# A change to a kernel

A Trainium2 kernel in raw Bass. Each change is traced through the code before it is run; then its result is given, and at the end why.

## The inputs

From the reference program:

~~~python
kernel_name = 'mk_cond_resid_d4_seqx_r8_717b29'
~~~

The reference program's inputs, by name, type and shape:

~~~text
x: float32 [32, 32, 512]
itok_B_0_15: int32 [32]
itok_B_0_2: int32 [32]
itok_B_3_7: int32 [32]
itok_Bx16_0_63: int32 [32, 16]
itok_B_207_1644: int32 [32]
L0_cond_weights: float32 [16, 32, 32]
L1_cond_W: float32 [512, 512]
L1_cond_lora_A: float32 [5, 512, 32]
L1_cond_lora_B_w: float32 [512, 32]
L2_cond_weight: float32 [8, 512, 512]
L3_cond_Wq: float32 [4096, 512]
L3_cond_Wk: float32 [1024, 512]
L3_cond_Wv: float32 [1024, 512]
L3_cond_Wo: float32 [512, 4096]
L3_cond_q_norm_w: float32 [128]
L3_cond_k_norm_w: float32 [128]
L3_cond_k_cache: float32 [64, 32, 8, 128]
L3_cond_v_cache: float32 [64, 32, 8, 128]
~~~

## The kernel

This version passes the check below. Parts that the changes do not touch are left out, as marked.

~~~python
from contextlib import ExitStack
import concourse.bass as bass
import numpy as np
from concourse import mybir
F32 = mybir.dt.float32
F32R = mybir.dt.float32r
I32 = mybir.dt.int32
ALU = mybir.AluOpType
ACT = mybir.ActivationFunctionType
AX_X = mybir.AxisListType.X
P = 128
BANK = 512
B, S, H = 32, 32, 512
TOK = B * S
TT = TOK // P
BT = P // S
KC = H // P
# ... lines 18 to 20 left out
NE = 8
D, HQ, HK = 128, 32, 8
REP = HQ // HK
QW = REP * D
WE = QW + 2 * D
QK = QW + D
PAGES, PS, NPP = 64, 32, 16
L = NPP * PS
KEYS = L + S
NCH = L // P
# ... lines 31 to 37 stand in the diff
HALF = D // 2
MASKED = 1e30
# ... lines 40 to 42 left out
IN_RANGE = "the block table holds numbers of pages"
PI_IN = float(np.nextafter(np.float32(np.pi), np.float32(0.0)))
def f32(ap):
    return ap.bitcast(F32)
# ... lines 47 to 54 stand in the diff
        return self.ctx.enter_context(self.nc.semaphore(f"{self.prefix}_{name}"))
def three_pass(pe, out, w_hi, w_lo, x_hi, x_lo, first, last):
# ... lines 57 to 63 stand in the diff
        w0 = room[:, 3 * TT * P:].rearrange("p (t c) -> p t c", t=TT)
        low_t = room[:, 0:TT * P].rearrange("p (t c) -> p t c", t=TT)
        bw_t = room[:, TT * P:TT * P + H]
        idx = m.sb("idx", [1, 2, B], I32)
# ... lines 68 to 73 left out
        bw_n = m.sb("bw_n", [R, H])
        lab_i = m.sb("lab_i", [P, B], I32)
        lab = m.sb("lab", [P, TT])
# ... lines 77 to 83 stand in the diff
        picked = [[w2a[:, r, b] for b in range(BT)] for r in range(2)]
        picked.append([x[:, i * H:(i + 1) * H] for x in spare for i in range(2)])
# ... lines 86 to 166 left out
        def load_w0(eng, engine, part):
            eng.wait_ge(idx_in, 32)
            eng.wait_ge(w0_zero, 1)
            tiles = W0_TILES[part]
            for b, s in enumerate(states(engine, tiles), tiles[0] * BT):
                t, r = b // BT, slice((b % BT) * S, (b % BT + 1) * S)
                eng.dma_start(w0[r, t, r], inp["L0_cond_weights"][bass.ds(s, 1)].rearrange("a c d -> (a c) d")).then_inc(w0_in[part], 16)
        with nc.Block() as block:
            @block.sync
            def _(sp):
# ... lines 177 to 187 left out
                for e in range(NE):
                    sp.dma_start(w2t[:, e], inp["w2_t"][e].rearrange("(k p) o -> p k o", p=P)).then_inc(w2_in, 16)
# ... lines 190 to 195 left out
                sp.dma_start(len_i[:], inp["itok_B_207_1644"].partition_broadcast(P)).then_inc(rope_in, 16)
                for t in range(TT):
                    sp.wait_ge(x_new, 2 * TT + t + 1)
                    sp.dma_start(x3_d[t], x[:, t, :]).then_inc(x3_out, 16)
                sp.wait_ge(x3_out, 16 * TT)
                sp.wait_ge(w_in, 16)
            @block.gpsimd
            def _(pool):
                g = nc.gpsimd
                g.memset(w0, 0.0).then_inc(w0_zero, 1)
                g.memset(ident[:], 0.0).then_inc(ident_made, 1)
# ... lines 207 to 219 left out
                def table(i, half, values, weights):
# ... lines 221 to 228 left out
            def _(pe):
                def end(u, ins):
# ... lines 231 to 284 left out
            def _(act):
                load_w0(act, mybir.EngineType.Activation, 0)
                def pick(g):
# ... lines 288 to 290 left out
                    for b in BY_ACT[k]:
                        act.activation(picked[g % SLOTS][b], adapter_rows(t, b, k, adapter), ACT.Copy).then_inc(picked_act, 1)
                for i, u in enumerate(uses):
# ... lines 294 to 298 left out
                    if u in split_no:
# ... lines 300 to 302 left out
                        act.activation(xT_hi[:, :, j * P:(j + 1) * P], bank[:].rearrange("p (k t) -> p k t", k=KC),
                                       ACT.Copy).then_inc(split_hi, 1)
                    elif kind == "low" and j < KC:
                        if j == 0:
                            act.wait_ge(w1_in, 16)
                        act.activation(w1_hi[:, j, :], w1n[:, j, :], ACT.Copy).then_inc(w1_hi_done, 1)
                    elif kind == "L1" and j == TT - 3:
                        adapter = adapters(mybir.EngineType.Activation)
                        act.wait_ge(w2_in, 16 * NE)
                        for g in range(SLOTS):
                            pick(g)
                    elif kind == "x2T":
# ... lines 315 to 319 left out
                        act.activation(x2t[j % 2], bank[:].rearrange("p (k t) -> p k t", k=KC), ACT.Copy).then_inc(x2_turned, 1)
# ... lines 321 to 324 left out
            def _(dve):
# ... lines 326 to 375 left out
                for i, u in enumerate(uses):
# ... lines 377 to 385 left out
                    if u == ("L1", TT - 1):
                        adapter = adapters(mybir.EngineType.DVE)
                        dve.wait_ge(w2_in, 16 * NE)
# ... lines 389 to 426 left out
def pages_of(nc, table, b, first, count, engine):
    return nc.values_load_multi_w_load_instructions(table[0:1, bass.ds(b * NPP + first, count)], engines=[engine],
                                                    min_val=0, max_val=PAGES - 1,
                                                    skip_runtime_bounds_check_because=IN_RANGE)[1]
def load_new_keys(eng, q_d, k_d, b, q, tile, sem):
# ... lines 432 to 440 stand in the diff
    eng.dma_start(tile[r, j // PPT, :], v_pages[bass.ds(page, 1)].rearrange("a s c -> (a s) c")).then_inc(sem, 16)
# ... lines 442 to 457 stand in the diff
        power = m.sb("power", [P, REP + 1])
        floor = m.sb("floor", [P, REP + 1])
        qst = [m.sb(f"qst{i}", [P, BT, ST]) for i in range(2)]
        vst = [m.sb(f"vst{i}", [P, D]) for i in range(4)]
        ps = [m.psum(f"ps{i}", [P, 2 * BANK]) for i in range(2)]
        pt = m.psum("pt", [P, 2 * BANK])
        w_in = [w_in0, m.sem("w_in1")]
# ... lines 465 to 475 left out
        turned = m.sem("turned")
# ... lines 477 to 481 left out
        UNROLL = 2 * TT
# ... lines 483 to 492 left out
        with nc.Block() as block:
            @block.sync
            def _(sp):
                sp.sem_inc(stage_free, 2)
                load_head(sp, inp, 1, wn[1][:], w_in[1])
                sp.dma_start(table[:], inp["itok_Bx16_0_63"].rearrange("(a b) j -> a (b j)", a=1)).then_inc(ids_in, 16)
                sp.wait_ge(ids_in, 16)
                def body(it, j, tail):
                    n, c, t, slot = it * UNROLL + j, it * 2 + j // TT, j % TT, j // TT
# ... lines 502 to 513 left out
                    sp.dma_start(v_d[tile, bass.ds(c, 1), :, :].rearrange("b a s d -> (b a) s d"), vst[j % 4][:]).then_inc(stored, 16)
                    if last_head:
                        for i in VALUES_IN[t]:
                            load_value_page(sp, inp, vc0, i, pages0[i], v_in0)
                        for i in KEYS_IN[t]:
                            load_key_page(sp, inp, kT0, i, pages0[i], kq_in0)
                    sp.wait_ge(stored, (n + 1) * 48)
# ... lines 521 to 527 stand in the diff
            @block.tensor
            def _(pe):
                def multiply(j):
                    t, slot = j % TT, j // TT % 2
# ... lines 532 to 540 left out
                def body(it, j, tail):
                    n, c, t, slot = it * UNROLL + j, it * 2 + j // TT, j % TT, j // TT
# ... lines 543 to 550 left out
                    for h in range(REP + 1):
                        o = pt[:, h * P:(h + 1) * P]
                        last = pe.transpose(o, qn[j % 2][:, h * P:(h + 1) * P], ident[:])
                    last.then_inc(turned, 1)
                loop(pe, body)
# ... lines 556 to 561 stand in the diff
                def squares(j, n):
                    act.wait_ge(mm_done, n + 1)
                    if not isinstance(n, int) or n >= 2:
                        act.wait_ge(reduced, n - 1)
                    act.activation(sq[j % 2][:, 0:QW], ps[j % 2][:, 0:QW], ACT.Square).then_inc(q_squared, 1)
                    act.wait_ge(k_roped, n + 1)
                    act.activation(sq[j % 2][:, QW:QK], ps[j % 2][:, QW:QK], ACT.Square).then_inc(squared, 1)
                    if not isinstance(n, int) or n >= 4:
                        act.wait_ge(stage_free, n - 1)
                    act.activation(vst[j % 4][:], ps[j % 2][:, QK:WE], ACT.Copy).then_inc(v_staged, 1)
                squares(0, 0)
                squares(1, 1)
                def body(it, j, tail):
                    n, c, t, slot = it * UNROLL + j, it * 2 + j // TT, j % TT, j // TT
                    if split_at(t, tail and slot == 1):
                        if t == 0:
                            act.wait_ge(w_in[1 - slot], (it + 1 + slot) * 16)
                        k = SPLIT_AT[t]
                        act.activation(wt_hi[1 - slot][:, k, :], wn[1 - slot][:, k, :], ACT.Copy).then_inc(w_hi_done, 1)
                    if not (tail and j >= UNROLL - 2):
                        squares(j + 2, n + 2)
                    act.wait_ge(turned, n + 1)
# ... lines 584 to 587 left out
                    act.activation(qst[j % 2][:, :, QS:ST], k_src, ACT.Copy).then_inc(q_staged, 1)
                loop(act, body)
            @block.vector
            def _(dve):
# ... lines 592 to 598 left out
                def rope(j, n):
# ... lines 600 to 610 left out
                    v.tensor_tensor(tb[s][:, QW + HALF:QK], k[:, lo], sn_k[:, t, hi], ALU.mult).then_inc(k_roped, 1)
# ... lines 612 to 616 left out
                    v.tensor_reduce(ss[s][:], sq[s][:].rearrange("p (h d) -> p h d", h=REP + 1), AX_X, ALU.add).then_inc(reduced, 1)
                rope(0, 0)
                rope(1, 1)
                def body(it, j, tail):
                    n, c, t, slot = it * UNROLL + j, it * 2 + j // TT, j % TT, j // TT
# ... lines 622 to 628 left out
            def _(pool):
                g = nc.gpsimd
                g.memset(power[:], -0.5)
                g.memset(floor[:], D * EPS).then_inc(pool_step, 1)
                pool.wait_ge(pool_step, 1)
                def body(it, j, tail):
                    n, s = it * UNROLL + j, j % 2
                    pool.wait_ge(roped, n + 1)
                    g.tensor_tensor(ta[s][:], ta[s][:], tb[s][:], ALU.add).then_inc(pool_step, 1)
# ... lines 638 to 645 left out
                    g.tensor_tensor(rows(qn), rows(ta), r, ALU.mult).then_inc(normed, 1)
                loop(pool, body)
SL = 8
# ... lines 649 to 660 stand in the diff
        KA, KB = PA * PS, (PG - PA) * PS
        PAD = 2 * KA
        kT = [kT0, m.sb("kT1", [P, PG, HK, PS])]
        k_hi = [m.sb(f"k_hi{i}", [P, PG, PS], F32R) for i in range(SPLITS)]
# ... lines 665 to 667 left out
        vc = [vc0, m.sb("vc1", [P, NCH, HK * D])]
        q = [q0, m.sb("q1", [P, HK, QS])]
        vd = [m.sb(f"vd{i}", [P, HK // GROUP, D]) for i in range(2)]
# ... lines 671 to 686 stand in the diff
        lens_ready = m.sem("lens_ready")
        kq_in = [kq_in0, m.sem("kq_in1")]
        v_in = [v_in0, m.sem("v_in1")]
        k_hi_done = m.sem("k_hi_done")
# ... lines 691 to 697 stand in the diff
        may_reduce = m.sem("may_reduce")
        scored = m.sem("scored")
# ... lines 700 to 702 left out
        turned = m.sem("turned")
        new_turned = m.sem("new_turned")
# ... lines 705 to 710 left out
        gathered = m.sem("gathered")
        valued = m.sem("valued")
        o_staged = m.sem("o_staged")
        o_stored = [m.sem(f"o_stored{i}") for i in range(2)]
# ... lines 715 to 718 left out
            return (j // GROUP * (GROUP + 1) + GROUP) % 2
        def load_keys(eng, b, slot, pages):
# ... lines 721 to 744 stand in the diff
                        if not tail:
# ... lines 746 to 757 stand in the diff
                for half in range(2):
# ... lines 759 to 767 stand in the diff
                g.iota(key_no[:, 0:L], pattern=[[1, L]], base=0, channel_multiplier=0,
# ... lines 769 to 795 stand in the diff
                for j in range(UNROLL):
                    body(B // 2 - 1, j, False, True)
            @block.tensor
            def _(pe):
                def scores(j, n, group):
                    i, x = j % 2, j % SPLITS
                    qh, ql = (a[j // GROUP % 2][:, j % GROUP, :] for a in (q_hi, q_lo))
                    if j % GROUP == 0:
                        pe.wait_ge(q_split, (group + 1) * GROUP)
                    pe.wait_ge(k_split, n + 1)
                    three_pass(pe, ps[i][:, 0, 0:KA], qh, ql, k_hi[x][:, 0:PA, :], k_lo[x][:, 0:PA, :], True, True)
# ... lines 807 to 818 stand in the diff
                    pe.transpose(bank[:, P:2 * P], inv[:, half * P:(half + 1) * P], ident[:]).then_inc(inv_turned, 1)
                def values(j, n):
                    s, h = j // HK % 2, j % HK
                    cols = slice(h * D, (h + 1) * D)
# ... lines 823 to 826 left out
                def new_values(j, group):
                    s, g = j // HK % 2, j // GROUP % 2
                    pe.wait_ge(new_kept, group + 1)
                    pe.matmul(po[g][:], vd[s][:, g, :], pnT[g][:].rearrange("p h q -> p (h q)"), start=False,
                              stop=True).then_inc(valued, GROUP)
# ... lines 832 to 839 left out
                def body(it, j, tail):
                    n = it * UNROLL + j
                    b = it * 2 + j // HK
                    group = it * (UNROLL // GROUP) + j // GROUP
                    late = tail and j + 2 >= UNROLL
# ... lines 845 to 852 stand in the diff
                        scores(j + AHEAD, n + AHEAD, group + 1)
                    if j % GROUP == GROUP - 2:
# ... lines 855 to 860 left out
                    if not late:
# ... lines 862 to 865 left out
                        elif x % GROUP == 1:
                            pe.wait_ge(new_kept, group + 1)
# ... lines 868 to 873 left out
                for j in range(UNROLL):
                    body(B // 2 - 1, j, True)
            @block.vector
            def _(dve):
                v = nc.vector
                for i in range(2):
                    v.memset(ps[i][:, 1, KB:KA], 0.0).then_inc(padded, 1)
                v.tensor_copy(lens[:], len_i[:]).then_inc(lens_ready, 1)
# ... lines 882 to 888 stand in the diff
                    v.tensor_scalar(mask[slot][:], key_no[:], lens[:, bass.ds(b, 1)], MASKED, ALU.is_ge, ALU.mult).then_inc(masked, 1)
                def q_part(g, it):
                    s, h = g * GROUP // HK % 2, g * GROUP % HK
                    return q[s][:, h:h + GROUP, :], q_hi[g % 2], q_lo[g % 2]
                def split_q_hi(g, it, group):
# ... lines 894 to 900 stand in the diff
                    dve.wait_ge(q_hi_done, group + 1)
                    src, hi, lo = q_part(g, it)
                    v.tensor_tensor(lo[:], src, f32(hi[:]), ALU.subtract).then_inc(q_split, GROUP)
                def minimum(j, n, b):
# ... lines 905 to 917 stand in the diff
                    v.reciprocal(inv[:, bass.ds(b * HK, HK)], total[s][:]).then_inc(inverted, 1)
                def keep(j, n):
                    dve.wait_ge(turned, n + 1)
# ... lines 921 to 930 left out
                minimum(1, 1, 0)
# ... lines 932 to 940 stand in the diff
                        keep(j + 1, n + 1)
                    if not (tail and g >= UNROLL // GROUP):
                        if j % GROUP == 0:
# ... lines 944 to 956 stand in the diff
                for j in range(UNROLL):
                    body(B // 2 - 1, j, True)
# ... lines 959 to 973 stand in the diff
                    for h in range(GROUP):
                        r = slice(h * S, (h + 1) * S)
                        a = act.activation(pnT[j // GROUP % 2][r, h, :], pt[new_bank_of(j)][r, 0:P], ACT.Copy)
                    a.then_inc(new_kept, 1)
                def keep_inv(half, j):
                    act.wait_ge(inv_turned, half + 1)
                    act.activation(invT[:, half, :], pt[new_bank_of(j)][:, P:2 * P], ACT.Copy).then_inc(inv_kept, 1)
                def split_k(j, n, it):
# ... lines 982 to 1022 stand in the diff
    UNROLL = 2 * Q
    CS = CH // SL
# ... lines 1025 to 1030 stand in the diff
        o_hi = [m.sb(f"o_hi{i}", [P, CQ, P], F32R) for i in range(2)]
        o_lo = [m.sb(f"o_lo{i}", [P, CQ, P], F32R) for i in range(2)]
        inv = [room_b[:, i * BT * CQ * S:(i + 1) * BT * CQ * S].rearrange("p (b x) -> p b x", b=BT) for i in range(2)]
        x3, y = ([room[:, (2 * a + i) * H:(2 * a + i + 1) * H] for i in range(2)] for a in range(2))
        py = [m.psum(f"py{i}", [P, BANK]) for i in range(2)]
# ... lines 1036 to 1046 left out
        with nc.Block() as block:
            @block.sync
            def _(sp):
                def load_o(it, i):
# ... lines 1051 to 1053 left out
                    scale = inv_d[bass.ds(t * BT, BT), q * CQ * S:(q + 1) * CQ * S]
                    sp.dma_start(inv[s], scale.partition_broadcast(P)).then_inc(inv_in[s], 16)
                    if q == 0:
# ... lines 1057 to 1062 stand in the diff
                    load_wo(sp, inp, s, wn[s % 2], w_in[s % 2])
                    if s == 3:
                        load_o(0, 1)
                def store(t, s):
                    sp.wait_ge(summed, t + 1)
                    sp.dma_start(out_d[bass.ds(t, 1)].rearrange("a p h -> (a p) h"), y[s]).then_inc(stored[s], 16)
# ... lines 1069 to 1088 left out
            def _(pe):
# ... lines 1090 to 1107 left out
            def _(act):
                def split_w(q):
                    for c in range(q * CQ, (q + 1) * CQ, WG):
                        s = c // CS
                        act.wait_ge(w_in[s % 2], 16 * (s // 2 + 1))
                        act.activation(wt_hi[:, c:c + WG, :], wn[s % 2][:, c % CS:c % CS + WG, :], ACT.Copy).then_inc(w_hi, 1)
                def body(it, i):
# ... lines 1115 to 1120 left out
                    act.activation(dst, src, ACT.Copy).then_inc(o_hi_done, 1)
# ... lines 1122 to 1129 left out
            def _(pool):
# ... lines 1131 to 1140 left out
            def _(dve):
# ... lines 1142 to 1175 left out
def program(nc, inp, out):
    x3_d = nc.dram_tensor("x3_scratch", [TT, P, H], F32).ap()
    q_d = nc.dram_tensor("q_scratch", [B, HK, D, QS], F32).ap()
    k_d = nc.dram_tensor("k_scratch", [B, D, HK * S], F32).ap()
    v_d = nc.dram_tensor("v_scratch", [B, HK, S, D], F32).ap()
    o_d = nc.dram_tensor("o_scratch", [B, D, HK * P], F32).ap()
    inv_d = nc.dram_tensor("inv_scratch", [B * HK, P], F32).ap()
    with ExitStack() as ctx:
        m = Bench(nc, ctx, "all")
        ident = m.sb("ident", [P, P])
        room_a = m.sb("room_a", [P, PG * HK * PS])
# ... lines 1187 to 1209 stand in the diff
          "L3_cond_Wo", "L3_cond_q_norm_w", "L3_cond_k_norm_w", "L3_cond_k_cache", "L3_cond_v_cache"]
def inverse_frequencies():
    return (np.float32(1.0) / np.power(np.float32(THETA), np.arange(0, D, 2, dtype=np.float32) / np.float32(D))).astype(np.float32)
def laid_out(inputs):
    a = {n: np.asarray(inputs[n]) for n in INPUTS}
    heads = lambda n: a[n].reshape(HK, -1, H)
    rows = np.concatenate([heads("L3_cond_Wq"), heads("L3_cond_Wk"), heads("L3_cond_Wv")], axis=1)
    for n in ("L3_cond_Wq", "L3_cond_Wk", "L3_cond_Wv"):
# ... lines 1218 to 1224 stand in the diff
    a["w2_t"] = a.pop("L2_cond_weight").transpose(0, 2, 1)
    a["rope_inv_freq"] = inverse_frequencies()
# ... lines 1227 to 1238 left out
~~~

## The check

Each version is built for the chip and then run in the instruction-level simulator with its race detector on. The run must end, and the outputs must be finite and agree with the reference within bounds. A version can fail by a data race, a semaphore race, a deadlock, NaN or inf, wrong values, a read of memory that it has not written, or a refusal by the build. The simulator fills memory that was never written with NaN and refuses most reads of bytes that still belong to an earlier tile.

## Change 1, to the kernel above

~~~diff
--- before.py
+++ after.py
@@ -31,7 +31,8 @@
 PPT = P // PS
 QS = REP * S
 PG = NPP + 1
-POOL_PAGES = 6
+EARLY_PAGES = 44
+COPIES = {"dve": range(0, 6), "act": range(6, 11), "pool": range(11, 16)}
 ST = QS + S
 THETA, EPS = 10000.0, 1e-6
 SCALE = float(1.0 / np.sqrt(D))
@@ -47,8 +48,8 @@
 class Bench:
     def __init__(self, nc, ctx, prefix):
         self.nc, self.ctx, self.prefix = nc, ctx, prefix
-    def sb(self, name, shape, dt=F32):
-        return self.ctx.enter_context(self.nc.sbuf_tensor(f"{self.prefix}_{name}", shape, dt))
+    def sb(self, name, shape, dt=F32, side=None):
+        return self.ctx.enter_context(self.nc.sbuf_tensor(f"{self.prefix}_{name}", shape, dt, side=side))
     def psum(self, name, shape):
         return self.ctx.enter_context(self.nc.psum_tensor(f"{self.prefix}_{name}", shape, F32))
     def sem(self, name):
@@ -57,7 +58,7 @@
     pe.matmul(out, w_lo, x_hi, start=first, stop=False)
     pe.matmul(out, w_hi, x_lo, start=False, stop=False)
     return pe.matmul(out, w_hi, x_hi, start=False, stop=last)
-def stage_layers(nc, inp, ident, xT_hi, xT_lo, tabs, len_i, x, spare_a, spare_b, wn0, w_in, x3_d):
+def stage_layers(nc, inp, ident, xT_hi, xT_lo, tabs, len_i, x, spare_a, spare_b, w2t, wn0, w_in, x3_d):
     with ExitStack() as ctx:
         m = Bench(nc, ctx, "lay")
         room = tabs[:].rearrange("p a t d -> p (a t d)")
@@ -77,7 +78,6 @@
         lab_of = m.sb("lab_of", [P, LR])
         low_own = [m.sb(f"low_own{i}", [P, LR]) for i in range(2)]
         low = m.sb("low", [P, TT, P])
-        w2t = m.sb("w2t", [P, NE, KC, H])
         SLOTS = 3
         w2a = m.sb("w2a", [P, 2, BT, H])
         spare = spare_a[:, 0:2 * H], spare_b[:, 0:2 * H]
@@ -432,9 +432,10 @@
     eng.dma_start(q[:], q_d[bass.ds(b, 1)].rearrange("a h d x -> d (a h) x")).then_inc(sem, 16)
     eng.dma_start(tile[:, NPP].rearrange("p h t -> p (h t)"), k_d[bass.ds(b, 1)].rearrange("a d x -> (a d) x")).then_inc(sem, 16)
 def load_key_page(eng, inp, tile, j, page, sem):
-    k_pages = inp["k_cache_t"].rearrange("g d h s -> g d (h s)")
     eng.dma_start(tile[:, j].rearrange("p h t -> p (h t)"),
-                  k_pages[bass.ds(page, 1)].rearrange("a d x -> (a d) x")).then_inc(sem, 16)
+                  inp["k_cache_t"][:, bass.ds(page, 1), :].rearrange("d a x -> d (a x)")).then_inc(sem, 16)
+def load_cache(eng, inp, cache, first, end, sem):
+    eng.dma_start(cache[:, first:end, :], inp["k_cache_t"][:, first:end, :]).then_inc(sem, 16)
 def load_value_page(eng, inp, tile, j, page, sem):
     v_pages = inp["L3_cond_v_cache"].rearrange("g s h d -> g s (h d)")
     r = slice(j % PPT * PS, (j % PPT + 1) * PS)
@@ -442,16 +443,13 @@
 def load_head(eng, inp, c, tile, sem):
     src = inp["wqkv_t"][bass.ds(c, 1)].rearrange("a (k p) e -> p (a k) e", p=P)
     eng.dma_start(tile, src).then_inc(sem, 16)
-def stage_project(nc, inp, ident, xT_hi, xT_lo, tabs, wn0, w_in0, table, q0, kT0, vc0, kq_in0, v_in0, q_d, k_d, v_d):
+def stage_project(nc, inp, ident, xT_hi, xT_lo, tabs, wn0, w_in0, table, q0, kT0, vc0, kq_in0, v_in0, cache, kc_in, wn1, work, q_d, k_d, v_d):
     with ExitStack() as ctx:
         m = Bench(nc, ctx, "prj")
-        wn = [wn0, m.sb("wn1", [P, KC, WE])]
+        wn = [wn0, wn1]
         wt_hi = [m.sb(f"wt_hi{i}", [P, KC, WE], F32R) for i in range(2)]
         wt_lo = [m.sb(f"wt_lo{i}", [P, KC, WE], F32R) for i in range(2)]
-        sq = [m.sb(f"sq{i}", [P, QK]) for i in range(2)]
-        ta = [m.sb(f"ta{i}", [P, QK]) for i in range(2)]
-        tb = [m.sb(f"tb{i}", [P, QK]) for i in range(2)]
-        qn = [m.sb(f"qn{i}", [P, QK]) for i in range(2)]
+        sq, ta, tb, qn = ([work[:, (2 * a + i) * QK:(2 * a + i + 1) * QK] for i in range(2)] for a in range(4))
         ss = [m.sb(f"ss{i}", [P, REP + 1]) for i in range(2)]
         rs = [m.sb(f"rs{i}", [P, REP + 1]) for i in range(2)]
         rstd = [m.sb(f"rstd{i}", [P, REP + 1]) for i in range(2)]
@@ -521,7 +519,7 @@
                     sp.sem_inc(stage_free, 1)
                     if last_head and t == 1:
                         load_new_keys(sp, q_d, k_d, 0, q0, kT0, kq_in0)
-                VALUES_IN = [range(0, 2), range(2, 4), (4,), (5,), (6,), (7,), (8,), (9,)]
+                VALUES_IN = [range(t * NPP // TT, (t + 1) * NPP // TT) for t in range(TT)]
                 KEYS_IN = [(), (), range(0, 4), range(4, 8), range(8, 12), range(12, 16), (), ()]
                 pages0 = pages_of(nc, table, 0, 0, NPP, mybir.EngineType.SP)
                 loop(sp, body)
@@ -556,6 +554,8 @@
             @block.scalar
             def _(act):
                 act.sem_inc(q_staged, 2)
+                for i in range(4):
+                    load_cache(act, inp, cache, i * EARLY_PAGES // 4, (i + 1) * EARLY_PAGES // 4, kc_in)
                 act.wait_ge(w_in[0], 16)
                 for k in range(KC):
                     act.activation(wt_hi[0][:, k, :], wn[0][:, k, :], ACT.Copy).then_inc(w_hi_done, 1)
@@ -649,12 +649,14 @@
 def load_wo(eng, inp, s, tile, sem):
     w = HQ * D // SL
     eng.dma_start(tile[:], inp["wo_t"][s * w:(s + 1) * w].rearrange("(c p) o -> p c o", p=P)).then_inc(sem, 16)
-def stage_attend(nc, inp, ident, table, len_i, wo, wo_in, q0, kT0, vc0, kq_in0, v_in0, q_d, k_d, v_d, o_d, inv_d):
+def stage_attend(nc, inp, ident, table, len_i, wo, wo_in, q0, kT0, vc0, kq_in0, v_in0, cache, kc_in, q_d, k_d, v_d, o_d, inv_d):
     GROUP = 4
     UNROLL = 2 * HK
     AHEAD = 4
     SPLITS = 4
     EARLY = 7
+    RING = 4
+    KQ_FIRST, KQ_NEXT = 16 * (PG + 1), 32
     with ExitStack() as ctx:
         m = Bench(nc, ctx, "att")
         PA = (PG + 1) // 2
@@ -671,16 +673,15 @@
         lens = m.sb("lens", [P, B])
         key_no = m.sb("key_no", [P, PAD])
         mask = [m.sb(f"mask{i}", [P, PAD]) for i in range(2)]
-        neg = [m.sb(f"neg{i}", [P, PAD]) for i in range(2)]
         nmax = [m.sb(f"nmax{i}", [P, 1]) for i in range(2)]
-        prob = [m.sb(f"prob{i}", [P, GROUP, KEYS]) for i in range(2)]
+        prob = [m.sb(f"prob{i}", [P, PAD]) for i in range(RING)]
         pn = [m.sb(f"pn{i}", [P, GROUP, S]) for i in range(2)]
         total = [m.sb(f"total{i}", [P, HK]) for i in range(2)]
         inv = m.sb("inv", [P, B * HK])
         invT = m.sb("invT", [P, 2, P])
         pT = [m.sb(f"pT{i}", [P, NCH, P]) for i in range(2)]
         pnT = [m.sb(f"pnT{i}", [P, GROUP, P]) for i in range(2)]
-        ost = [m.sb(f"ost{i}", [P, HK, P]) for i in range(2)]
+        ost = [m.sb(f"ost{i}", [P, GROUP, P]) for i in range(2)]
         ps = [m.psum(f"ps{i}", [P, 2, BANK]) for i in range(2)]
         pt = [m.psum(f"pt{i}", [P, BANK]) for i in range(2)]
         po = [m.psum(f"po{i}", [P, BANK]) for i in range(2)]
@@ -691,7 +692,7 @@
         q_hi_done = m.sem("q_hi_done")
         k_split = m.sem("k_split")
         q_split = m.sem("q_split")
-        v_pool_in = [m.sem(f"v_pool_in{i}") for i in range(2)]
+        copied = {who: m.sem(f"copied_{who}") for who in COPIES}
         numbered = m.sem("numbered")
         padded = m.sem("padded")
         masked = m.sem("masked")
@@ -721,24 +722,33 @@
             load_new_keys(eng, q_d, k_d, b, q[slot], kT[slot], kq_in[slot])
             for j, page in enumerate(pages):
                 load_key_page(eng, inp, kT[slot], j, page, kq_in[slot])
+        def staged_page(slot, j):
+            return kT[slot][:, j].rearrange("p h t -> p (h t)")
+        def cached_page(page):
+            return cache[:, bass.ds(page, 1), :].rearrange("p a x -> p (a x)")
         def load_new_values(eng, b, slot):
             eng.dma_start(vd[slot][:], v_d[bass.ds(b, 1)].rearrange("a (g h) s d -> (a h s) g d", g=HK // GROUP)
                           ).then_inc(v_in[slot], 16)
         def load_values(eng, b, slot, pages):
             load_new_values(eng, b, slot)
-            for j in range(NPP - POOL_PAGES):
+            for j in range(NPP):
                 load_value_page(eng, inp, vc[slot], j, pages[j], v_in[slot])
         with nc.Block() as block:
             @block.sync
             def _(sp):
-                for slot in range(2):
-                    sp.sem_inc(o_stored[slot], 16)
+                for i in range(2):
+                    sp.sem_inc(o_stored[i], 16)
                 pages = pages_of(nc, table, 1, 0, NPP, mybir.EngineType.SP)
                 load_new_values(sp, 0, 0)
                 load_keys(sp, 1, 1, pages)
+                load_cache(sp, inp, cache, EARLY_PAGES, PAGES, kc_in)
                 load_values(sp, 1, 1, pages)
-                for i in range(2):
-                    load_wo(sp, inp, i, wo[i], wo_in[i])
+                load_wo(sp, inp, 0, wo, wo_in)
+                def store_out(b, g):
+                    sp.wait_ge(o_staged, b * (HK // GROUP) + g + 3)
+                    cols = slice(g * GROUP * P, (g + 1) * GROUP * P)
+                    sp.dma_start(o_d[bass.ds(b, 1), :, cols].rearrange("a d x -> (a d) x"),
+                                 ost[g][:].rearrange("p h x -> p (h x)")).then_inc(o_stored[g], 16)
                 def body(it, tail):
                     for slot in range(2):
                         b = it * 2 + slot
@@ -746,12 +756,12 @@
                             pages = pages_of(nc, table, b + 2, 0, NPP, mybir.EngineType.SP)
                             sp.wait_ge(q_split, (b + 1) * HK)
                             sp.wait_ge(k_split, (b + 1) * HK)
-                            load_keys(sp, b + 2, slot, pages)
+                            load_new_keys(sp, q_d, k_d, b + 2, q[slot], kT[slot], kq_in[slot])
+                        store_out(b, 0)
+                        if not tail:
                             sp.wait_ge(valued, (b + 1) * HK)
                             load_values(sp, b + 2, slot, pages)
-                        sp.wait_ge(o_staged, (b + 1) * (HK // GROUP) + 2)
-                        sp.dma_start(o_d[bass.ds(b, 1)].rearrange("a d x -> (a d) x"),
-                                     ost[slot][:].rearrange("p h x -> p (h x)")).then_inc(o_stored[slot], 16)
+                        store_out(b, 1)
                 with sp.Fori(0, B // 2 - 1) as it:
                     body(it, False)
                 body(B // 2 - 1, True)
@@ -759,9 +769,9 @@
                     sp.wait_ge(inv_kept, half + 1)
                     sp.dma_start(inv_d[half * P:(half + 1) * P, :], invT[:, half, :]).then_inc(inv_stored, 16)
                 sp.wait_ge(inv_stored, 32)
-                for slot in range(2):
-                    sp.wait_ge(o_stored[slot], (B // 2 + 1) * 16)
-                    sp.wait_ge(wo_in[slot], 16)
+                for i in range(2):
+                    sp.wait_ge(o_stored[i], (B + 1) * 16)
+                sp.wait_ge(wo_in, 16)
             @block.gpsimd
             def _(pool):
                 g = nc.gpsimd
@@ -769,27 +779,24 @@
                        allow_small_or_imprecise_dtypes=True).then_inc(numbered, 1)
                 g.memset(key_no[:, L:KEYS], -1.0).then_inc(numbered, 1)
                 g.memset(key_no[:, KEYS:PAD], MASKED).then_inc(numbered, 1)
-                pages0 = pages_of(nc, table, 0, NPP - POOL_PAGES, POOL_PAGES, mybir.EngineType.Pool)
-                def load_first(pages):
-                    for i in pages:
-                        load_value_page(pool, inp, vc[0], NPP - POOL_PAGES + i, pages0[i], v_pool_in[0])
+                pool.sem_inc(copied["pool"], 2 * len(COPIES["pool"]))
                 def split(j, n):
                     pool.wait_ge(k_hi_done, n + 1)
                     g.tensor_tensor(k_lo[j % SPLITS][:], kT[j // HK % 2][:, :, j % HK, :], f32(k_hi[j % SPLITS][:]),
                                     ALU.subtract).then_inc(k_split, 1)
                 def body(it, j, first, tail):
+                    b, h = j // HK, j % HK
                     split(j, it * UNROLL + j)
-                    i = (j % HK + 1) % HK
-                    b = j // HK + (i < 1)
-                    if i < POOL_PAGES and not (first and b < 1) and not (tail and b >= 2):
-                        page, = pages_of(nc, table, it * 2 + b, NPP - POOL_PAGES + i, 1, mybir.EngineType.Pool)
-                        if not (first and b < 2):
-                            pool.wait_ge(valued, (it * 2 + b - 1) * HK)
-                        load_value_page(pool, inp, vc[b % 2], NPP - POOL_PAGES + i, page, v_pool_in[b % 2])
+                    if h < len(COPIES["pool"]) and not (first and b == 0) and not (tail and b == 1):
+                        i = COPIES["pool"][h]
+                        page, = pages_of(nc, table, it * 2 + b + 1, i, 1, mybir.EngineType.Pool)
+                        if first and h == 0:
+                            pool.wait_ge(kc_in, 16 * 5)
+                        if h == 0:
+                            pool.wait_ge(k_split, (it * 2 + b) * HK)
+                        g.tensor_copy(staged_page((b + 1) % 2, i), cached_page(page)).then_inc(copied["pool"], 1)
                 for j in range(UNROLL):
                     body(0, j, True, False)
-                    if j in (1, 2):
-                        load_first(range((j - 1) * POOL_PAGES // 2, j * POOL_PAGES // 2))
                 with pool.Fori(1, B // 2 - 1) as it:
                     for j in range(UNROLL):
                         body(it, j, False, False)
@@ -807,12 +814,12 @@
                     three_pass(pe, ps[i][:, 1, 0:KB], qh, ql, k_hi[x][:, PA:PG, :], k_lo[x][:, PA:PG, :],
                                True, True).then_inc(scored, 1)
                 def turn(j, bank):
-                    p = prob[j // GROUP % 2][:, j % GROUP, :]
+                    p = prob[j % RING]
                     for c in range(NCH):
                         t = pe.transpose(bank[:, c * P:(c + 1) * P], p[:, c * P:(c + 1) * P], ident[:])
                     t.then_inc(turned, 1)
                 def turn_new(j, group, bank):
-                    pe.wait_ge(gathered, group + 1)
+                    pe.wait_ge(gathered, (group + 1) * GROUP)
                     pe.transpose(bank[:, 0:P], pn[j // GROUP % 2][:].rearrange("p h t -> p (h t)"), ident[:]).then_inc(new_turned, 1)
                 def turn_inv(half, bank):
                     pe.wait_ge(inverted, (half + 1) * B // 2)
@@ -845,8 +852,7 @@
                     if j % GROUP == 0:
                         pe.wait_ge(o_staged, group + 1)
                     if j % HK == 0:
-                        pe.wait_ge(v_in[j // HK], (it + 1) * (PG - POOL_PAGES) * 16)
-                        pe.wait_ge(v_pool_in[j // HK], (it + 1) * POOL_PAGES * 16)
+                        pe.wait_ge(v_in[j // HK], (it + 1) * PG * 16)
                     values(j, n)
                     if not (tail and j + AHEAD >= UNROLL):
                         pe.wait_ge(maxed, n + 3)
@@ -882,7 +888,7 @@
                 for slot in range(2):
                     v.memset(pnT[slot][:], 0.0).then_inc(zeroed, 1)
                 def smallest(j):
-                    halves = [a.rearrange("p (a k) -> p a k", a=2) for a in (neg[j % 2][:], mask[j // HK % 2][:])]
+                    halves = [a.rearrange("p (a k) -> p a k", a=2) for a in (prob[j % RING][:], mask[j // HK % 2][:])]
                     v.tensor_tensor_reduce(halves[0], halves[1], ps[j % 2][:, :, 0:KA], 1.0, 3.0e38,
                                            ALU.add, ALU.min, nmax[j % 2][:]).then_inc(maxed, 1)
                 def make_mask(b, slot):
@@ -894,7 +900,7 @@
                     if not isinstance(group, int) or group >= 2:
                         dve.wait_ge(scored, (group - 1) * GROUP)
                     if g * GROUP % HK == 0:
-                        dve.wait_ge(kq_in[g * GROUP // HK % 2], (it + g * GROUP // UNROLL + 1) * 16 * (PG + 1))
+                        dve.wait_ge(kq_in[g * GROUP // HK % 2], (it + g * GROUP // UNROLL) * KQ_NEXT + KQ_FIRST)
                     src, hi, lo = q_part(g, it)
                     v.tensor_copy(hi[:], src).then_inc(q_hi_done, 1)
                 def split_q_lo(g, it, group):
@@ -905,13 +911,18 @@
                     dve.wait_ge(scored, n + 1)
                     if not isinstance(n, int) or n >= 2:
                         dve.wait_ge(exped, n - 1)
+                    if not isinstance(n, int) or n >= RING:
+                        dve.wait_ge(turned, n - RING + 1)
+                        dve.wait_ge(gathered, n - RING + 1)
                     if j % HK == 0:
                         dve.wait_ge(masked, b + 1)
                     dve.sem_inc(may_reduce, 1)
                     smallest(j)
-                def gather(j, n):
+                def gather(j, n, group):
+                    if j % GROUP == 0 and (not isinstance(group, int) or group >= 2):
+                        dve.wait_ge(new_turned, group - 1)
                     dve.wait_ge(exped, n + 1)
-                    v.tensor_copy(pn[j // GROUP % 2][:], prob[j // GROUP % 2][:, :, L:KEYS]).then_inc(gathered, 1)
+                    v.tensor_copy(pn[j // GROUP % 2][:, j % GROUP, :], prob[j % RING][:, L:KEYS]).then_inc(gathered, 1)
                 def invert(j, n, b):
                     s = j // HK % 2
                     dve.wait_ge(exped, n + 1)
@@ -932,9 +943,20 @@
                 make_mask(1, 1)
                 keep(0, 0)
                 minimum(2, 2, 0)
+                gather(0, 0, 0)
+                gather(1, 1, 0)
+                dve.sem_inc(copied["dve"], 2 * len(COPIES["dve"]))
+                def copy_page(it, j, pages):
+                    slot, h = j // HK, j % HK - 2
+                    if h == 0:
+                        dve.wait_ge(kc_in, 16 * 5)
+                        dve.wait_ge(k_split, (it * 2 + slot + 1) * HK)
+                    v.tensor_copy(staged_page(slot, COPIES["dve"][h]), cached_page(pages[h])).then_inc(copied["dve"], 1)
                 def body(it, j, tail):
                     n, g = it * UNROLL + j, j // GROUP + 2
                     group = it * (UNROLL // GROUP) + g
+                    if not tail and j % HK == 2:
+                        pages[:] = pages_of(nc, table, it * 2 + j // HK + 2, COPIES["dve"][0], len(COPIES["dve"]), mybir.EngineType.DVE)
                     if not (tail and j + 3 >= UNROLL):
                         minimum(j + 3, n + 3, it * 2 + (j + 3) // HK)
                     if not (tail and j + 1 >= UNROLL):
@@ -944,13 +966,16 @@
                             split_q_hi(g, it, group)
                         if j % GROUP == 2:
                             split_q_lo(g, it, group)
-                    if j % GROUP == 1:
-                        gather(j + 2, n + 2)
+                    if not (tail and j + 2 >= UNROLL):
+                        gather(j + 2, n + 2, it * (UNROLL // GROUP) + (j + 2) // GROUP)
                     if j % HK == HK - 3:
                         invert(j + 2, n + 2, it * 2 + j // HK)
                     if not tail and j % HK == HK - 4:
                         dve.wait_ge(maxed, n + 4)
                         make_mask(it * 2 + 2 + j // HK, j // HK)
+                    if not tail and 2 <= j % HK < 2 + len(COPIES["dve"]):
+                        copy_page(it, j, pages)
+                pages = []
                 with dve.Fori(0, B // 2 - 1) as it:
                     for j in range(UNROLL):
                         body(it, j, False)
@@ -959,15 +984,15 @@
             @block.scalar
             def _(act):
                 act.sem_inc(o_staged, 2)
+                act.sem_inc(copied["act"], 2 * len(COPIES["act"]))
                 act.wait_ge(zeroed, 2)
-                def exps(j, n, b, group):
+                def exps(j, n, b):
                     s, h = j // HK % 2, j % HK
-                    if j % GROUP == 0 and (not isinstance(group, int) or group >= 2):
-                        act.wait_ge(new_turned, group - 1)
                     if h == 0 and (not isinstance(b, int) or b >= 2):
                         act.wait_ge(inverted, b - 1)
                     act.wait_ge(maxed, n + 1)
-                    act.activation(prob[j // GROUP % 2][:, j % GROUP, :], neg[j % 2][:, 0:KEYS], ACT.Exp, bias=nmax[j % 2][:, 0:1], scale=-1.0,
+                    x = prob[j % RING][:, 0:KEYS]
+                    act.activation(x, x, ACT.Exp, bias=nmax[j % 2][:, 0:1], scale=-1.0,
                                    accum_out=total[s][:, h:h + 1]).then_inc(exped, 1)
                 def keep_new(j, group):
                     act.wait_ge(new_turned, group + 1)
@@ -982,41 +1007,53 @@
                     if not isinstance(n, int) or n >= SPLITS:
                         act.wait_ge(scored, n - SPLITS + 1)
                     if j % HK == 0:
-                        act.wait_ge(kq_in[j // HK % 2], (it + j // UNROLL + 1) * 16 * (PG + 1))
+                        act.wait_ge(kq_in[j // HK % 2], (it + j // UNROLL) * KQ_NEXT + KQ_FIRST)
+                        for who in COPIES:
+                            act.wait_ge(copied[who], (it * 2 + j // HK + 1) * len(COPIES[who]))
                     act.activation(k_hi[j % SPLITS][:], kT[j // HK % 2][:, :, j % HK, :], ACT.Copy).then_inc(k_hi_done, 1)
                 split_k(0, 0, 0)
                 split_k(1, 1, 0)
-                exps(0, 0, 0, 0)
+                exps(0, 0, 0)
                 split_k(2, 2, 0)
                 split_k(3, 3, 0)
-                exps(1, 1, 0, 0)
-                exps(2, 2, 0, 0)
+                exps(1, 1, 0)
+                exps(2, 2, 0)
                 for i in range(SPLITS, EARLY):
                     split_k(i, i, 0)
+                def copy_page(it, j, pages):
+                    slot, h = j // HK, j % HK - 2
+                    if h == 0:
+                        act.wait_ge(kc_in, 16 * 5)
+                        act.wait_ge(k_split, (it * 2 + slot + 1) * HK)
+                    act.activation(staged_page(slot, COPIES["act"][h]), cached_page(pages[h]), ACT.Copy).then_inc(copied["act"], 1)
                 def body(it, j, tail):
                     n = it * UNROLL + j
                     group = it * (UNROLL // GROUP) + j // GROUP
+                    if not tail and j % HK == 2:
+                        pages[:] = pages_of(nc, table, it * 2 + j // HK + 2, COPIES["act"][0], len(COPIES["act"]), mybir.EngineType.Activation)
                     if j % GROUP == GROUP - 1:
                         if tail and j in INV_AT:
                             keep_inv(INV_AT.index(j), j)
                         keep_new(j, group)
                     if not (tail and j + 3 >= UNROLL):
-                        exps(j + 3, n + 3, it * 2 + (j + 3) // HK, group + (j % GROUP + 3) // GROUP)
+                        exps(j + 3, n + 3, it * 2 + (j + 3) // HK)
                     if not (tail and j + EARLY >= UNROLL):
                         split_k(j + EARLY, n + EARLY, it)
+                    if not tail and 2 <= j % HK < 2 + len(COPIES["act"]):
+                        copy_page(it, j, pages)
                     if j % GROUP == GROUP - 1:
                         g = j // GROUP
                         act.wait_ge(valued, (group + 1) * GROUP)
-                        if g % 2 == 0:
-                            act.wait_ge(o_stored[j // HK], (it + 1) * 16)
-                        act.activation(ost[j // HK][:, g % 2 * GROUP:(g % 2 + 1) * GROUP, :],
+                        act.wait_ge(o_stored[g % 2], (it * 2 + j // HK + 1) * 16)
+                        act.activation(ost[g % 2][:],
                                        po[g % 2][:].rearrange("p (h q) -> p h q", h=GROUP), ACT.Copy).then_inc(o_staged, 1)
+                pages = []
                 with act.Fori(0, B // 2 - 1) as it:
                     for j in range(UNROLL):
                         body(it, j, False)
                 for j in range(UNROLL):
                     body(B // 2 - 1, j, True)
-def stage_output(nc, inp, ident, wn, w_in, room, room_b, o_d, inv_d, x3_d, out_d):
+def stage_output(nc, inp, ident, wo, wo_in, room, room_b, o_d, inv_d, x3_d, out_d):
     CH = HQ * D // P
     Q = 4
     CQ = CH // Q
@@ -1025,6 +1062,8 @@
     WG = 2
     with ExitStack() as ctx:
         m = Bench(nc, ctx, "out")
+        wn = [wo, m.sb("wn1", [P, HQ // SL, H])]
+        w_in = [wo_in, m.sem("w_in1")]
         wt_hi = m.sb("wt_hi", [P, CH, H], F32R)
         wt_lo = m.sb("wt_lo", [P, CH, H], F32R)
         o_n = [m.sb(f"o_n{i}", [P, BT, CQ * S]) for i in range(2)]
@@ -1057,6 +1096,7 @@
                         x = x3_d[bass.ds(t, 1)].rearrange("a p h -> (a p) h")
                         sp.dma_start(x3[i // Q % 2], x).then_inc(x3_in[i // Q % 2], 16)
                 load_o(0, 0)
+                load_wo(sp, inp, 1, wn[1], w_in[1])
                 for s in range(2, SL):
                     sp.wait_ge(w_hi, (s - 1) * CS // WG)
                     sp.wait_ge(w_lo, (s - 1) * CS // WG)
@@ -1187,23 +1227,30 @@
         room_b = m.sb("room_b", [P, NCH * HK * D])
         x = room_a[:, 0:TT * H].rearrange("p (t h) -> p t h", t=TT)
         wn0 = room_b[:, 0:KC * WE].rearrange("p (k e) -> p k e", k=KC)
+        wn1 = room_a[:, 0:KC * WE].rearrange("p (k e) -> p k e", k=KC)
         kT0 = room_a[:].rearrange("p (j h t) -> p j h t", j=PG, h=HK)
         vc0 = room_b[:].rearrange("p (c x) -> p c x", c=NCH)
         q0 = m.sb("q0", [P, HK, QS])
-        kq_in0, v_in0 = m.sem("kq_in0"), m.sem("v_in0")
+        kq_in0, v_in0, kc_in = m.sem("kq_in0"), m.sem("v_in0"), m.sem("kc_in")
         table = m.sb("table", [1, B * NPP], I32)
         len_i = m.sb("len_i", [P, B], I32)
-        with ExitStack() as early:
-            e = Bench(nc, early, "early")
-            xT_hi = e.sb("xT_hi", [P, KC, TOK], F32R)
-            xT_lo = e.sb("xT_lo", [P, KC, TOK], F32R)
-            tabs = e.sb("tabs", [P, 4, TT, D])
-            w_in = e.sem("w_in")
-            stage_layers(nc, inp, ident, xT_hi, xT_lo, tabs, len_i, x, q0[:].rearrange("p h q -> p (h q)"), room_b[:, KC * WE:], wn0, w_in, x3_d)
-            stage_project(nc, inp, ident, xT_hi, xT_lo, tabs, wn0, w_in, table, q0, kT0, vc0, kq_in0, v_in0, q_d, k_d, v_d)
-        wo = [m.sb(f"wo{i}", [P, HQ // SL, H]) for i in range(2)]
-        wo_in = [m.sem(f"wo_in{i}") for i in range(2)]
-        stage_attend(nc, inp, ident, table, len_i, wo, wo_in, q0, kT0, vc0, kq_in0, v_in0, q_d, k_d, v_d, o_d, inv_d)
+        with ExitStack() as far:
+            f = Bench(nc, far, "far")
+            cache = f.sb("cache", [P, PAGES, HK * PS], side="right")
+            cells = cache[:].rearrange("p g x -> p (g x)")
+            w2t = cells.rearrange("p (e k o) -> p e k o", e=NE, k=KC)
+            work = cells[:, EARLY_PAGES * HK * PS:]
+            with ExitStack() as early:
+                e = Bench(nc, early, "early")
+                xT_hi = e.sb("xT_hi", [P, KC, TOK], F32R)
+                xT_lo = e.sb("xT_lo", [P, KC, TOK], F32R)
+                tabs = e.sb("tabs", [P, 4, TT, D])
+                w_in = e.sem("w_in")
+                stage_layers(nc, inp, ident, xT_hi, xT_lo, tabs, len_i, x, q0[:].rearrange("p h q -> p (h q)"), room_b[:, KC * WE:], w2t, wn0, w_in, x3_d)
+                stage_project(nc, inp, ident, xT_hi, xT_lo, tabs, wn0, w_in, table, q0, kT0, vc0, kq_in0, v_in0, cache, kc_in, wn1, work, q_d, k_d, v_d)
+            wo = m.sb("wo", [P, HQ // SL, H])
+            wo_in = m.sem("wo_in")
+            stage_attend(nc, inp, ident, table, len_i, wo, wo_in, q0, kT0, vc0, kq_in0, v_in0, cache, kc_in, q_d, k_d, v_d, o_d, inv_d)
         stage_output(nc, inp, ident, wo, wo_in, room_a, room_b, o_d, inv_d.rearrange("(b h) q -> b (h q)", b=B), x3_d, out.rearrange("(t b) s h -> t (b s) h", b=BT))
 INPUTS = ["x", "itok_B_0_15", "itok_B_0_2", "itok_B_3_7", "itok_Bx16_0_63", "itok_B_207_1644", "L0_cond_weights",
           "L1_cond_W", "L1_cond_lora_A", "L1_cond_lora_B_w", "L2_cond_weight", "L3_cond_Wq", "L3_cond_Wk", "L3_cond_Wv",
@@ -1218,7 +1265,7 @@
         del a[n]
     a["wqkv_t"] = rows.transpose(0, 2, 1)
     a["wo_t"] = a.pop("L3_cond_Wo").T
-    a["k_cache_t"] = a.pop("L3_cond_k_cache").transpose(0, 3, 2, 1)
+    a["k_cache_t"] = a.pop("L3_cond_k_cache").transpose(3, 0, 2, 1).reshape(D, PAGES, HK * PS)
     a["w1_t"] = a.pop("L1_cond_W").T
     a["lora_a_t"] = a.pop("L1_cond_lora_A").transpose(1, 0, 2).reshape(H, LR)
     a["lora_b_t"] = a.pop("L1_cond_lora_B_w").T
~~~

### Trace

1. Hunks in order.
   - Constants: `POOL_PAGES` goes; `EARLY_PAGES = 44` and `COPIES` (dve 0-5, act 6-10, pool 11-15) arrive.
   - `Bench.sb` gains `side`.
   - `w2t` becomes a view of `cache`.
   - `load_key_page` uses a [D, PAGES, 256] source; `load_cache` is new.
   - Project: `wn1` is a view of `room_a`; `sq, ta, tb, qn` are views of `work`; `VALUES_IN` covers 16 pages; ACT issues four cache loads on `kc_in`.
   - Attend: `neg` goes, `prob` is a ring of four, `ost` is per group, `copied` semaphores appear, `kq_in` counts change, keys are copied from `cache` by three engines, and `gather` runs per head.
   - Output: `wn[1]` and its semaphore become local.
   - `program`: `cache` sits on the right side; `k_cache_t` is laid out anew.

2. Views. `cache` has 64*256 = 16384 floats. `w2t` needs 8*4*512 = 16384. `work` starts at page 44 and has 20*256 = 5120 floats; eight buffers of `QK` = 640 need 5120. The index `(2 * a + i) * QK` runs 0..7 and is disjoint. Early loads fill pages 0-43 only, so they miss `work`.

3. Space in project, bytes per partition.
   - Outer: 512 + 17408 + 16384 + 4096 + 2048 + 128 = 40576.
   - Cache 65536 gives 106112; early 3*16384 gives 155264.
   - `wt_hi` and `wt_lo`, 49152, give 204416; `qst` 5120 and `vst` 2048 give 211584. Eight small tensors take 256 if padded to 32, giving 211840.
   - The Trainium skill gives 224 KiB minus 16 KiB scratch, about 208 KiB. It fits by about 1,000.

4. Space in attend.
   - 106112 + `wo` 8192 + `kT1` 17408 = 131712. `k_hi` and `k_lo` at 8704 each (the latter's line is left out) give 149120.
   - `q_hi`, `q_lo` (left out, taken as 2048 per slot) give 157312; `vc1` 16384, `q1` 4096, `vd` 2048 give 179840.
   - `lens` 128, `key_no` 2304, `mask` 4608, `nmax` 64 give 186944.
   - `prob` 4*2304 = 9216, `pn` 1024, `total` 64, `inv` 1024, `invT` 1024 give 199296.
   - `pT` 4096, `pnT` 4096, `ost` 4096 give 211584, below about 212,800. Output still holds two 8192-byte weight tiles, as it did.

5. Does `wn1` collide with `x` or `kT0`? The layers stage waits `x3_out, 16 * TT` before its block ends, so `x` is stored. Head 7 is the last user of `wn1`, and `split_at` consumes it during head 6. Key pages are loaded from t = 2 of head 7, after `wait_ge(stored, (n + 1) * 48)` for tile 1, whose matmuls used the split weights. `load_new_keys` at t = 1 writes page 16, floats 4096 and up, beyond 3072. The pool or DVE half of the split is left out, but its product is needed by those matmuls.

6. Load counts.
   - `kq_in`: two new loads plus 16 pages = 18*16 = 288 = `KQ_FIRST`, since `PG + 1` = 18. Later batches add 32 = `KQ_NEXT`. Batch 2 waits for 320, batch 4 for 352.
   - `v_in`: 16 + 1 = 17 = `PG` per batch.
   - `kc_in`: four loads on ACT plus one on SP = 80, and every wait is for the whole `16 * 5`, so no partial sum can pass it.

7. Page copies. ACT waits `(b + 1) * len` on `copied[who]`. The initial increments 12, 10 and 10 cover batches 0 and 1. DVE copies batch b+2 in its bodies 8b+2..8b+7, ACT in 8b+2..8b+6, pool in h 0..4 of batch b+1. For batch 2 the DVE count reaches 18 = 3*6, the others 15. In the tail, pool copies batch 31 with local b = 0 and skips b = 1; DVE and ACT end at `it` = 14 with batches 30 and 31.

8. Do copies overwrite keys still being read? DVE and ACT wait `k_split, (it * 2 + slot + 1) * HK`, which counts every `k_lo` of batch b, each made after its `k_hi`. Pool at batch b' writes the slot of b'-1 after `k_split, b' * HK`. SP's `load_new_keys` writes only page 16, a disjoint range. `k_lo` reads all copied pages after `k_hi_done`, which follows ACT's waits on all three `copied`; this also supplies the wait the Trainium skill's GPSIMD page asks for between Pool instructions where cores differ.

9. Can those waits deadlock? At DVE body 8b+2, `k_split` of 8(b+1) needs `k_hi` of head 8b+7, issued in ACT body 8b. That needs `scored` >= 8b+4, from PE body 8b-1, and `maxed` from DVE body 8b. Nothing asks for DVE body 8b+3. ACT body 8b+9 waits for batch b+2's copies: DVE's end at body 8b+7, which needs exps only through head 8b+9, done in ACT body 8b+6. Pool's copies need `k_hi` of heads up to 8b+12, issued by ACT body 8b+5.

10. Ring of four. `minimum` of head n waits `turned` and `gathered` >= n-3, so head n-4 has been transposed and gathered. At body n the call is for n+3 and needs `turned` >= n; the preceding `keep(n)` already needed n+1. `gathered` stands at n+2. At n = 4 both waits are for 1, met by `turned` in the prologue and `gather(0)`. `exps` works in place after `maxed`, so it inherits the ordering. The pad columns 544-575 are written but not read.

11. `pn` reuse. Group 2 starts with `gather(8)` in body 6 and waits `new_turned` >= 1. PE's `turn_new` of group 0 waits `gathered` >= 4, given by body 1. The exact PE line that calls it is left out; the neighbouring condition is `j % GROUP == GROUP - 2`. The last gather is head 255 in tail body 13.

12. `ost`. `o_staged` starts at 2; group 2b+g makes it 2b+g+3, which `store_out` awaits. ACT waits `o_stored[g]` >= (b+1)*16: 16 initially for b = 0, 32 after the first store. The end wait is 33*16. SP loads `b + 2` values after `valued, (b + 1) * HK`, as both `vc` and `vd` need.

13. Layout and legality. `transpose(3, 0, 2, 1)` turns page, token, head, d into d, page, head, token, the order that `staged_page` has. All copies are fp32 SBUF to SBUF on 128 partitions, legal on DVE, ACT and pool. Each engine loads its own page numbers from `table`. Whether `sbuf_tensor` takes `side=None` is builder behaviour not printed.

14. Output. `wo` holds slice 0 with `wo_in` = 16, and `load_wo(sp, inp, 1, wn[1], w_in[1])` gives 16 for s = 1, as `16 * (s // 2 + 1)` asks.

15. Weighing. No fault was found. The riskiest new access is the engine copies into `kT`, closed by the `k_split` waits before them and the `copied` waits before `split_k`. Remaining risk lies in the narrow space totals and in omitted lines. The forecast is that it passes.

Verdict before the run: it passes the check (chance of passing: 82 in 100).

### Result

The version deadlocked.

~~~text
DeadlockException: Deadlock detected!
simulate(): machine quiescent with 38 timeline(s) still parked — deadlock:
  core 0 I-5852: parked on SemWait { wait: SyncWait { sync_type: semaphore, id: 165, ant_name: Some("att_q_split"), wait_mode: sem_ge_reg, wait_value: None, wait_reg: Some("SP_tmp_5849") }, receive_overhead_ns: 0 }
  core 0 I-6143: parked on SemWait { wait: SyncWait { sync_type: semaphore, id: 162, ant_name: Some("att_k_hi_done"), wait_mode: sem_ge_imm, wait_value: Some(1), wait_reg: None }, receive_overhead_ns: 35 }
  core 0 I-6563: parked on SemWait { wait: SyncWait { sync_type: semaphore, id: 164, ant_name: Some("att_k_split"), wait_mode: sem_ge_imm, wait_value: Some(1), wait_reg: None }, receive_overhead_ns: 29 }
[cut]
~~~

## Trying a fix

The cut message leaves three waits. Pool's first `split` waits `att_k_hi_done` for 1, PE's first `scores` waits `att_k_split` for 1, and SP waits on `att_q_split`. So ACT never passed `split_k(0, 0, 0)`. With `j % HK == 0` it asks `copied["dve"]` for 6. The change places DVE's opening increment of 12 after `minimum(0...)` through `minimum(2, 2, 0)`, `keep(0, 0)`, `gather(0, 0, 0)` and `gather(1, 1, 0)`. Each `minimum` first needs `scored`, so the circle is: DVE increment, scores, `k_split`, `k_hi_done`, DVE increment. Batches 0 and 1 are loaded by DMA, so this credit depends on no DVE work; it has to be given before DVE's first wait on `scored`. ACT and Pool already give theirs before their waits.

~~~diff
--- before.py
+++ after.py
@@ -885,4 +885,5 @@
                 for i in range(2):
                     v.memset(ps[i][:, 1, KB:KA], 0.0).then_inc(padded, 1)
+                dve.sem_inc(copied["dve"], 2 * len(COPIES["dve"]))
                 v.tensor_copy(lens[:], len_i[:]).then_inc(lens_ready, 1)
                 for slot in range(2):
@@ -946,5 +947,4 @@
                 gather(0, 0, 0)
                 gather(1, 1, 0)
-                dve.sem_inc(copied["dve"], 2 * len(COPIES["dve"]))
                 def copy_page(it, j, pages):
                     slot, h = j // HK, j % HK - 2
~~~

The credit of 12 now comes ahead of every printed DVE wait, so `split_k(0, 0, 0)` finds 12, 10 and 10 and scoring can start. Totals stay the same: batch 2 still waits for 18, 15 and 15. The first real DVE copy still waits for `k_split` 8. No memory is added, and the build already passed. The remaining risk is a second fault in the in-place `prob` ring, the page copies or a left-out line, which the early deadlock would have hidden. Chance of passing: 86 in 100.

The patched version passed the check.

The run confirms that posting the credit ahead of DVE's waits lets the whole kernel finish with right values; the patched version was not run on a chip. The patch cures the fault, adds no order, and gives up no overlap and no part of the change. ACT's and Pool's credits already stand early, so no other printed place needs mending. The try's `minimum(0...)` is a guess at a left-out line; the printed `minimum(1, 1, 0)` carries the same argument.

## Why change 1 failed

The deciding rule comes from the code: an engine does not pass its own unmet wait, so a starting credit behind such a wait does not exist yet for the others. Before the change ACT's `split_k` waited on `kq_in` alone at head 0, and nothing there depended on DVE. The hang guide in the Trainium skill names unsatisfiable semaphore waits as a cause, so a chip would hang too (not run).

The trace in hindsight. Step 7 went wrong: "The initial increments 12, 10 and 10 cover batches 0 and 1." The amounts are right. That all three are posted before ACT first needs them was assumed, and the hunks show where each `sem_inc` stands.

Step 9 asked "Can those waits deadlock?" but traced only the loop bodies. The prologue was never walked. Putting `split_k(0, 0, 0)`, which precedes `exps(0, 0, 0)` on ACT, beside `gather(0, 0, 0)` with its `dve.wait_ge(exped, n + 1)`, which precedes the credit on DVE, closes the cycle from printed lines alone.

Step 10 took `gather(0)` as executed in the prologue; in the failing version it is never reached. Step 15's "No fault was found" falls with these. The build and the run of the patched version bear out the narrow space totals and the count sums as sufficient.

To carry over. When a change adds a wait that is first met by a starting credit from another engine, check where that `sem_inc` stands in the other engine's prologue: nothing before it may depend on the waiting engine getting past the new wait. Walk the prologue as well as the loop.
